# Vector-engine order of the tail: when the third sample tile's output stage runs relative to the last tile's interaction work

A Trainium2 kernel in raw Bass, reviewed for correctness before it was run.

## The reference

~~~python
import numpy as np
import jax
import jax.numpy as jnp
def _softmax(x, axis=-1):
    return jax.nn.softmax(x, axis=axis)
def _gelu(x):
    return jax.nn.gelu(x, approximate=True)
def _silu(x):
    return jax.nn.silu(x)
def _sigmoid(x):
    return jax.nn.sigmoid(x)
def _layernorm(x, axis=-1, eps=1e-05):
    m = jnp.mean(x, axis=axis, keepdims=True)
    v = jnp.var(x, axis=axis, keepdims=True)
    return (x - m) / jnp.sqrt(v + eps)
def _scatter_add(tgt, idx, src, axis=0):
    return tgt.at[idx].add(src)
def _segment_sum(src, seg, n):
    return jax.ops.segment_sum(src, seg, n)
kernel_name = 'mk_dlrm_tower_d1_rec_r8_9a555a'
def setup_inputs(seed: int=0):
    np.random.seed(seed)
    _w = jnp.asarray
    def _rec_inputs():
        import jax
        import jax.numpy as jnp
        _tk = jax.random.key(seed)
        ids = jnp.stack([jax.random.randint(jax.random.fold_in(_tk, 200 + f), (512,), 0, v, jnp.int32) for f, v in enumerate([125000, 1000, 12500, 12500, 1250, 1000, 1250, 12500, 1000, 1000, 1000, 1250, 1000, 1000, 1000, 12500, 1000, 12500, 1250, 1000, 1250, 12500, 12500, 1250, 1250, 1000])], axis=1)
        tbl_0 = 0.05 * jax.random.normal(jax.random.fold_in(_tk, 500 + 0), (125000, 128), jnp.float32)
        tbl_1 = 0.05 * jax.random.normal(jax.random.fold_in(_tk, 500 + 1), (1000, 128), jnp.float32)
        tbl_2 = 0.05 * jax.random.normal(jax.random.fold_in(_tk, 500 + 2), (12500, 128), jnp.float32)
        tbl_3 = 0.05 * jax.random.normal(jax.random.fold_in(_tk, 500 + 3), (12500, 128), jnp.float32)
        tbl_4 = 0.05 * jax.random.normal(jax.random.fold_in(_tk, 500 + 4), (1250, 128), jnp.float32)
        tbl_5 = 0.05 * jax.random.normal(jax.random.fold_in(_tk, 500 + 5), (1000, 128), jnp.float32)
        tbl_6 = 0.05 * jax.random.normal(jax.random.fold_in(_tk, 500 + 6), (1250, 128), jnp.float32)
        tbl_7 = 0.05 * jax.random.normal(jax.random.fold_in(_tk, 500 + 7), (12500, 128), jnp.float32)
        tbl_8 = 0.05 * jax.random.normal(jax.random.fold_in(_tk, 500 + 8), (1000, 128), jnp.float32)
        tbl_9 = 0.05 * jax.random.normal(jax.random.fold_in(_tk, 500 + 9), (1000, 128), jnp.float32)
        tbl_10 = 0.05 * jax.random.normal(jax.random.fold_in(_tk, 500 + 10), (1000, 128), jnp.float32)
        tbl_11 = 0.05 * jax.random.normal(jax.random.fold_in(_tk, 500 + 11), (1250, 128), jnp.float32)
        tbl_12 = 0.05 * jax.random.normal(jax.random.fold_in(_tk, 500 + 12), (1000, 128), jnp.float32)
        tbl_13 = 0.05 * jax.random.normal(jax.random.fold_in(_tk, 500 + 13), (1000, 128), jnp.float32)
        tbl_14 = 0.05 * jax.random.normal(jax.random.fold_in(_tk, 500 + 14), (1000, 128), jnp.float32)
        tbl_15 = 0.05 * jax.random.normal(jax.random.fold_in(_tk, 500 + 15), (12500, 128), jnp.float32)
        tbl_16 = 0.05 * jax.random.normal(jax.random.fold_in(_tk, 500 + 16), (1000, 128), jnp.float32)
        tbl_17 = 0.05 * jax.random.normal(jax.random.fold_in(_tk, 500 + 17), (12500, 128), jnp.float32)
        tbl_18 = 0.05 * jax.random.normal(jax.random.fold_in(_tk, 500 + 18), (1250, 128), jnp.float32)
        tbl_19 = 0.05 * jax.random.normal(jax.random.fold_in(_tk, 500 + 19), (1000, 128), jnp.float32)
        tbl_20 = 0.05 * jax.random.normal(jax.random.fold_in(_tk, 500 + 20), (1250, 128), jnp.float32)
        tbl_21 = 0.05 * jax.random.normal(jax.random.fold_in(_tk, 500 + 21), (12500, 128), jnp.float32)
        tbl_22 = 0.05 * jax.random.normal(jax.random.fold_in(_tk, 500 + 22), (12500, 128), jnp.float32)
        tbl_23 = 0.05 * jax.random.normal(jax.random.fold_in(_tk, 500 + 23), (1250, 128), jnp.float32)
        tbl_24 = 0.05 * jax.random.normal(jax.random.fold_in(_tk, 500 + 24), (1250, 128), jnp.float32)
        tbl_25 = 0.05 * jax.random.normal(jax.random.fold_in(_tk, 500 + 25), (1000, 128), jnp.float32)
        _rk = jax.random.fold_in(_tk, 7)
        r_dense_x = -0.000514642 + 1.00011 * jax.random.normal(jax.random.fold_in(_rk, 101), (512, 128), jnp.float32)
        W_top1 = 0.0456912 * jax.random.normal(jax.random.fold_in(_tk, 801), (479, 512), jnp.float32)
        W_top2 = 0.0441942 * jax.random.normal(jax.random.fold_in(_tk, 802), (512, 256), jnp.float32)
        W_top3 = 0.0625 * jax.random.normal(jax.random.fold_in(_tk, 803), (256, 1), jnp.float32)
        b_top1 = jnp.zeros((512,), jnp.float32)
        b_top2 = jnp.zeros((256,), jnp.float32)
        return (r_dense_x, ids, tbl_0, tbl_1, tbl_2, tbl_3, tbl_4, tbl_5, tbl_6, tbl_7, tbl_8, tbl_9, tbl_10, tbl_11, tbl_12, tbl_13, tbl_14, tbl_15, tbl_16, tbl_17, tbl_18, tbl_19, tbl_20, tbl_21, tbl_22, tbl_23, tbl_24, tbl_25, W_top1, b_top1, W_top2, b_top2, W_top3)
    r_dense_x, ids, tbl_0, tbl_1, tbl_2, tbl_3, tbl_4, tbl_5, tbl_6, tbl_7, tbl_8, tbl_9, tbl_10, tbl_11, tbl_12, tbl_13, tbl_14, tbl_15, tbl_16, tbl_17, tbl_18, tbl_19, tbl_20, tbl_21, tbl_22, tbl_23, tbl_24, tbl_25, W_top1, b_top1, W_top2, b_top2, W_top3 = _rec_inputs()
    def _L0_rec_setup():
        import jax, jax.numpy as jnp
        import numpy as np
        F = 26
        D = 128
        B = 2048
        _TRIU_I, _TRIU_J = np.triu_indices(F + 1, k=1)
        _TRIU_I = jnp.asarray(_TRIU_I)
        _TRIU_J = jnp.asarray(_TRIU_J)
        key = jax.random.key(seed)
        k1, k2 = jax.random.split(key)
        sparse_x = jax.random.normal(k1, (B, F, D), dtype=jnp.float32)
        dense_x = jax.random.normal(k2, (B, D), dtype=jnp.float32)
        return {'sparse_x': sparse_x, 'dense_x': dense_x}
    _L0_rec_all = _L0_rec_setup()
    _L0_rec_in = {k: v for k, v in _L0_rec_all.items() if k in ()}
    del _L0_rec_all
    return {'r_dense_x': r_dense_x, 'ids': ids, 'tbl_0': tbl_0, 'tbl_1': tbl_1, 'tbl_2': tbl_2, 'tbl_3': tbl_3, 'tbl_4': tbl_4, 'tbl_5': tbl_5, 'tbl_6': tbl_6, 'tbl_7': tbl_7, 'tbl_8': tbl_8, 'tbl_9': tbl_9, 'tbl_10': tbl_10, 'tbl_11': tbl_11, 'tbl_12': tbl_12, 'tbl_13': tbl_13, 'tbl_14': tbl_14, 'tbl_15': tbl_15, 'tbl_16': tbl_16, 'tbl_17': tbl_17, 'tbl_18': tbl_18, 'tbl_19': tbl_19, 'tbl_20': tbl_20, 'tbl_21': tbl_21, 'tbl_22': tbl_22, 'tbl_23': tbl_23, 'tbl_24': tbl_24, 'tbl_25': tbl_25, 'W_top1': W_top1, 'b_top1': b_top1, 'W_top2': W_top2, 'b_top2': b_top2, 'W_top3': W_top3}
def reference(r_dense_x, ids, tbl_0, tbl_1, tbl_2, tbl_3, tbl_4, tbl_5, tbl_6, tbl_7, tbl_8, tbl_9, tbl_10, tbl_11, tbl_12, tbl_13, tbl_14, tbl_15, tbl_16, tbl_17, tbl_18, tbl_19, tbl_20, tbl_21, tbl_22, tbl_23, tbl_24, tbl_25, W_top1, b_top1, W_top2, b_top2, W_top3):
    import jax
    import jax.numpy as jnp
    def _L0_rec_ref(sparse_x, dense_x):
        import jax, jax.numpy as jnp
        import numpy as np
        F = 26
        D = 128
        B = 2048
        _TRIU_I, _TRIU_J = np.triu_indices(F + 1, k=1)
        _TRIU_I = jnp.asarray(_TRIU_I)
        _TRIU_J = jnp.asarray(_TRIU_J)
        combined = jnp.concatenate([sparse_x, dense_x[:, None, :]], axis=1)
        interact = jnp.einsum('bfd,bgd->bfg', combined, combined)
        return interact[:, _TRIU_I, _TRIU_J]
    e = jnp.stack([tbl_0[ids[:, 0]], tbl_1[ids[:, 1]], tbl_2[ids[:, 2]], tbl_3[ids[:, 3]], tbl_4[ids[:, 4]], tbl_5[ids[:, 5]], tbl_6[ids[:, 6]], tbl_7[ids[:, 7]], tbl_8[ids[:, 8]], tbl_9[ids[:, 9]], tbl_10[ids[:, 10]], tbl_11[ids[:, 11]], tbl_12[ids[:, 12]], tbl_13[ids[:, 13]], tbl_14[ids[:, 14]], tbl_15[ids[:, 15]], tbl_16[ids[:, 16]], tbl_17[ids[:, 17]], tbl_18[ids[:, 18]], tbl_19[ids[:, 19]], tbl_20[ids[:, 20]], tbl_21[ids[:, 21]], tbl_22[ids[:, 22]], tbl_23[ids[:, 23]], tbl_24[ids[:, 24]], tbl_25[ids[:, 25]]], axis=1)
    z = _L0_rec_ref(e, r_dense_x)
    z = z.reshape(z.shape[0], -1)
    h = jnp.concatenate([z, r_dense_x], axis=1)
    h = jnp.maximum(h @ W_top1 + b_top1, 0.0)
    h = jnp.maximum(h @ W_top2 + b_top2, 0.0)
    y = h @ W_top3
    return y
_drawn_inputs = setup_inputs
def setup_inputs(seed=0):
    import zlib
    import numpy as np
    out = dict(_drawn_inputs(seed))
    spreads = {'b_top1': (0.0, 0.1), 'b_top2': (0.0, 0.1)}
    factors = {}
    for name, (base, spread) in spreads.items():
        noise = np.random.default_rng([zlib.crc32(name.encode()), seed]).standard_normal(out[name].shape)
        drawn = base * np.exp(spread * noise) if base else spread * noise
        out[name] = jnp.asarray(drawn.astype(out[name].dtype))
    for name, factor in factors.items():
        out[name] = (out[name] * factor).astype(out[name].dtype)
    return out
~~~

## The kernel before

This version passed the check below.

~~~python
from contextlib import ExitStack
import concourse.bass as bass
from concourse import mybir
P = 128
B = 512
D = 128
NTAB = 26
F = NTAB + 1
DENSE = NTAB
PAIRS = F * (F - 1) // 2
N1, N2 = 512, 256
TILES = B // P
S = 32
SLOTS = P // S
BANK = 512
HALF = S // 2
C1, C2 = N1 // P, N2 // P
LOOKUP = [1, 5, 8, 9, 10, 12, 13, 14, 16, 19, 25]
NL = len(LOOKUP)
FULL = 9
LATER_T = 1
VOC = 1000
VC = 8
VK = VOC // VC
VM = VK // 16 * 16
VD = 3
ACHUNKS = [2, 2, 3, 2, 2, 3, 2, 3, 2, 2, 2]
ABEFORE = [sum(ACHUNKS[:_k]) for _k in range(NL + 1)]
AWAY = 3
RAW = 3
WARM = [3, 3]
LOC = VC // 2
ROWB = 3
RUN = 2
GATHER = [f for f in range(NTAB) if f not in LOOKUP] + LOOKUP[FULL:]
NGA = len(GATHER)
ORDER = GATHER + LOOKUP[:FULL] + [DENSE]
SLOT_OF = {f: n for n, f in enumerate(ORDER)}
GROUPS = [[4, 4, 4, 3, 2], [4, 4, 4, 3], [4, 4, 4, 3], [4, 4, 4, 2, 1]]
GROUP_AT = [(_t, _g, sum(GROUPS[_t][:_g]), _m) for _t in range(TILES) for _g, _m in enumerate(GROUPS[_t])]
FIRST = [sum(len(_g) for _g in GROUPS[:_t]) for _t in range(TILES + 1)]
GROUPS_AFTER = {2: [0], 3: [1], 4: [2], 5: [3], 6: [4], 7: [5], 8: [6]}
LEAD = 29
def first_tile(k):
    return 0 if k < FULL else LATER_T
FI = F - 1
GSIZE = [3, 3, 3, 3, 3, 3, 4, 4]
GFROM = [sum(GSIZE[:_g]) for _g in range(len(GSIZE))]
GPITCH = [_a + _m for _a, _m in zip(GFROM, GSIZE)]
GAT = [sum(_m * _p for _m, _p in zip(GSIZE[:_g], GPITCH)) for _g in range(len(GSIZE) + 1)]
ZC = 3
ZK = GAT[-1] // ZC
assert ZK * ZC == GAT[-1] and ZK <= P and sum(GSIZE) == FI
AHALF = 5
JPART = [0, GFROM[2], GFROM[AHALF], FI]
def pair_rows():
    row = {(a, b): a * (2 * F - a - 1) // 2 + b - a - 1 for a in range(F) for b in range(a + 1, F)}
    out = [None] * (ZC * P)
    for g, size in enumerate(GSIZE):
        for m in range(size):
            j = GFROM[g] + m + 1
            for i in range(j):
                c, n = divmod(GAT[g] + m * GPITCH[g] + i, ZK)
                out[c * P + n] = row[tuple(sorted((ORDER[i], ORDER[j])))]
    return out
def build(nc, denseT_in, ids, ids_lookup, tables, W1, W2, b1, b2w3_in, y):
    fp32 = mybir.dt.float32
    fp32r = mybir.dt.float32r
    u32 = mybir.dt.uint32
    i32 = mybir.dt.int32
    i16 = mybir.dt.int16
    ALU = mybir.AluOpType
    ACT = mybir.ActivationFunctionType
    with ExitStack() as ctx:
        def sb(name, shape, dt=fp32):
            return ctx.enter_context(nc.sbuf_tensor(name, shape, dt))
        def ps(name, shape):
            return ctx.enter_context(nc.psum_tensor(name, shape, fp32))
        def sem(name):
            return ctx.enter_context(nc.semaphore(name))
        ids_sb = sb("ids_sb", [P, TILES, NTAB], i32)
        ids_bc = sb("ids_bc", [P, NL, B], i16)
        rows = sb("rows", [P, ROWB, NGA, D])
        ident = sb("ident", [P, P])
        ident_r = sb("ident_r", [P, P], fp32r)
        vnr_i = sb("vnr_i", [P, VC], i32)
        ids_r = sb("ids_r", [P, TILES], fp32r)
        vnr = sb("vnr", [P, VC])
        table_raw = sb("table_raw", [VK, RAW, VC, D])
        table_hi = sb("table_hi", [VK, 2, VC, D], fp32r)
        table_lo = sb("table_lo", [VK, 2, VC, D], fp32r)
        onehot = sb("onehot", [VK, 2, VC, B], fp32r)
        away = sb("away", [VK, 2, AWAY, B])
        featT = sb("featT", [P, TILES, P // RUN, F, RUN])
        denseT = sb("denseT", [P, TILES, P])
        gramT = sb("gramT", [P, FI, S])
        z = sb("z", [P, 2, GAT[-1]])
        zT = sb("zT", [P, ZC, 2, P])
        w1 = sb("w1", [P, ZC + 1, N1])
        w2 = sb("w2", [P, C1, N2])
        b1c = sb("b1c", [P, C1])
        b2w3 = sb("b2w3", [P, 2, N2])
        h1T = sb("h1T", [P, 2, C1, P])
        h2b = sb("h2b", [P, N2])
        h2w = sb("h2w", [P, N2])
        y_sb = sb("y_sb", [P, TILES])
        ps_tp = [ps(f"ps_tp{i}", [P, 4, P]) for i in range(2)]
        ps_gram = ps("ps_gram", [P, 2, BANK])
        ps_z = ps("ps_z", [P, BANK // P, P])
        ps_h1 = [ps(f"ps_h1{i}", [P, TILES, P]) for i in range(2)]
        ps_h2_bank = ps("ps_h2", [P, BANK])
        vnr_ps = ps_z[0:VK, BANK // P - 1, 0:VC]
        last_z = [ps_tp[0][:, 0, :], ps_z[:, 1, :], ps_gram[:, 0, 0:P]]
        ps_h2 = [ps_h2_bank[:, 0:N2]] * (TILES - 1) + [ps_tp[1][:, 0:2, :].rearrange("p a b -> p (a b)")]
        first_half = [ps_h1[1][:, 0:TILES // 2, :].rearrange("d t p -> d (t p)"),
                      ps_tp[1][:, 0:TILES // 2, :].rearrange("d t p -> d (t p)")]
        table_bank = [ps_gram[:, k % 2, :] for k in range(FULL)] + [
            ps_h2_bank, ps_h1[1][:, :, :].rearrange("d t p -> d (t p)")]
        ids_in = sem("ids_in")
        bc_in = [sem(f"bc_in_{k}") for k in range(1, NL)]
        ids_r_ready = sem("ids_r_ready")
        first_ids = sem("first_ids")
        dense_in = sem("dense_in")
        dense_used = sem("dense_used")
        w1_in = sem("w1_in")
        w1_dense_in = sem("w1_dense_in")
        w2_in = sem("w2_in")
        small_in = sem("small_in")
        raw_in = [sem(f"raw_in_{i}") for i in range(RAW)]
        ident_zero = sem("ident_zero")
        ident_ready = sem("ident_ready")
        ident_r_ready = sem("ident_r_ready")
        vnr_ready = sem("vnr_ready")
        vnr_copied = sem("vnr_copied")
        rows_in = [[sem(f"rows_in_{t}_{g}") for g in range(len(GROUPS[t]))] for t in range(TILES)]
        hi_done = sem("hi_done")
        lo_done = sem("lo_done")
        onehot_dve = sem("onehot_dve")
        first_onehot = sem("first_onehot")
        away_done = sem("away_done")
        warm_done = sem("warm_done")
        onehot_act = sem("onehot_act")
        table_done = sem("table_done")
        table_used = sem("table_used")
        group_done = sem("group_done")
        group_used = sem("group_used")
        gram_done = sem("gram_done")
        gramT_done = sem("gramT_done")
        z_done = sem("z_done")
        z_act = sem("z_act")
        ztp_done = sem("ztp_done")
        zT_done = sem("zT_done")
        ztp_last = sem("ztp_last")
        zT_act = sem("zT_act")
        zT_dve = sem("zT_dve")
        h1_done = sem("h1_done")
        h1_relu = sem("h1_relu")
        h2_done = sem("h2_done")
        h2_biased = sem("h2_biased")
        y_ready = sem("y_ready")
        y_out = sem("y_out")
        def square(g):
            return gramT[:, GFROM[g]:GFROM[g] + GSIZE[g], 0:GPITCH[g]]
        def packed(t, g):
            return z[:, t % 2, GAT[g]:GAT[g + 1]].rearrange("p (j i) -> p j i", i=GPITCH[g])
        def ids_of(k):
            return ids_bc[0:VK, k, first_tile(k) * P:B]
        def h1_of(t, n):
            if t < TILES - 1:
                return ps_h1[t % 2][:, n, :]
            return ps_h1[1 - n // (C1 // 2)][:, n % (C1 // 2), :]
        block = ctx.enter_context(nc.Block())
        @block.sync
        def _(sp):
            def load_table(k):
                src = tables[LOOKUP[k]].rearrange("(k c) d -> k c d", c=VC)
                if k >= RAW:
                    sp.wait_ge(hi_done, k - RAW + 1)
                    sp.wait_ge(lo_done, 2 * (k - RAW + 1))
                sp.dma_start(table_raw[0:VM, k % RAW], src[0:VM]).then_inc(raw_in[k % RAW], 16)
                sp.dma_start(table_raw[VM:VK, k % RAW], src[VM:VK]).then_inc(raw_in[k % RAW], 16)
            def spread_ids(k):
                sp.dma_start(ids_bc[:, k, :], ids_lookup[:, k, :]).then_inc(bc_in[k - 1], 16)
            def load_w1(c):
                sp.dma_start(w1[:, c, :], W1[:, c, :]).then_inc(w1_in, 16)
            def load_w2(c):
                sp.dma_start(w2[:, 2 * c:2 * c + 2, :], W2[:, 2 * c:2 * c + 2, :]).then_inc(w2_in, 16)
            sp.dma_start(ids_sb[:, :, :], ids.rearrange("(p t) f -> p t f", t=TILES)).then_inc(ids_in, 16)
            load_table(0)
            spread_ids(1)
            load_table(1)
            spread_ids(2)
            load_table(2)
            spread_ids(3)
            load_table(3)
            spread_ids(4)
            for k in range(RAW + 1, NL):
                load_table(k)
                if k < NL - 1:
                    spread_ids(k + 1)
                if k == RAW + 1:
                    sp.dma_start(denseT[:, :, :], denseT_in.rearrange("d (t p) -> d t p", p=P)).then_inc(dense_in, 16)
                if k == RAW + 2:
                    sp.dma_start(w1[:, ZC, :], W1[:, ZC, :]).then_inc(w1_dense_in, 16)
            for c in range(ZC):
                load_w1(c)
            sp.dma_start(b1c[:, :], b1).then_inc(small_in, 16)
            for c in range(C1 // 2):
                load_w2(c)
            sp.dma_start(b2w3[:, :, :].rearrange("p a n -> p (a n)"), b2w3_in.broadcast_to([P, 2 * N2])).then_inc(small_in, 16)
            sp.wait_ge(y_ready, TILES)
            with nc.allow_non_contiguous_dma(reason="four results of a sample row are 16 bytes"):
                sp.dma_start(y.rearrange("(p t) o -> p (t o)", t=TILES), y_sb[:, :]).then_inc(y_out, 16)
            sp.wait_ge(y_out, 16)
        @block.gpsimd
        def _(pool):
            nc.gpsimd.memset(ident[:, :], 0.0).then_inc(ident_zero, 1)
            nc.gpsimd.iota(vnr_i[:, :], pattern=[[1, VC]], base=0, channel_multiplier=VC).then_inc(vnr_ready, 1)
            pool.wait_ge(ident_zero, 1)
            nc.gpsimd.affine_select(out=ident[:, :], in_=ident[:, :], compare_op=ALU.not_equal, fill=1.0,
                                    base=0, pattern=[[-1, P]], channel_multiplier=1).then_inc(ident_ready, 1)
            pool.wait_ge(ids_in, 16)
            for t in range(TILES):
                if t >= ROWB:
                    pool.wait_ge(group_done, FIRST[t - ROWB + 1])
                for g, count in enumerate(GROUPS[t]):
                    at = sum(GROUPS[t][:g])
                    for n in range(at, at + count):
                        f = GATHER[n]
                        nc.gpsimd.indirect_dma_start(
                            out=rows[:, t % ROWB, n, :], out_offset=None, in_=tables[f],
                            in_offset=bass.IndirectOffsetOnAxis(ap=ids_sb[:, t, f:f + 1].bitcast(u32), axis=0),
                        ).then_inc(rows_in[t][g], 16)
        @block.tensor
        def _(pe):
            def keep_busy(count):
                for _ in range(count):
                    nc.tensor.matmul(ps_h1[0][:, 0:ZC, :], ident_r[:, :],
                                     ident_r[:, :].rearrange("k (o p) -> k o p", o=1).broadcast_to([P, ZC, P]),
                                     start=True, stop=True)
            def lead_in(count):
                for n in range(count):
                    at = n % SLOTS * S
                    nc.tensor.matmul(ps_h1[0][at:at + FI, 0, 0:FI], ident[:, 0:FI], ident[:, 0:FI],
                                     start=True, stop=True, tile_position=(0, at))
            def broadcast_first_ids():
                pe.wait_ge(ids_r_ready, 1)
                for bank, tiles in zip(first_half + [ps_h2_bank], [range(TILES // 2), range(TILES // 2, TILES), range(TILES)]):
                    for n, t in enumerate(tiles):
                        last = nc.tensor.matmul(bank[:, n * P:(n + 1) * P], ids_r[:, t:t + 1].broadcast_to([P, P]),
                                                ident_r[:, :], start=True, stop=True)
                    last.then_inc(first_ids, 1)
            def lookup(k):
                if 2 <= k < FULL:
                    pe.wait_ge(table_used, k - 1)
                at = first_tile(k) * P
                pe.wait_ge(hi_done, k + 1)
                for n in range(2 * VC):
                    part, c = (n // VC, n % VC) if k == 0 else (n % 2, n // 2)
                    if c in (0, VD) and part == 0:
                        pe.wait_ge(*((first_onehot, 2 * (c // VD + 1)) if k == 0 else (onehot_dve, 2 * k + c // VD - 1)))
                    if c == VC - ACHUNKS[k] and part == 0:
                        pe.wait_ge(onehot_act, k + 1)
                    if c in (0, LOC) and part == 1:
                        pe.wait_ge(lo_done, 2 * k + c // LOC + 1)
                    last = nc.tensor.matmul(table_bank[k][:, at:B], (table_hi, table_lo)[part][:, k % 2, c, :],
                                            onehot[:, k % 2, c, at:B], start=n == 0, stop=n == 2 * VC - 1)
                last.then_inc(table_done, 1)
            def transpose_group(n):
                t, g, at, m = GROUP_AT[n]
                if n >= 2:
                    pe.wait_ge(group_used, n - 1)
                pe.wait_ge(rows_in[t][g], 16 * m)
                for k in range(m):
                    last = nc.tensor.transpose(ps_tp[n % 2][:, k, :], rows[:, t % ROWB, at + k, :], ident[:, :])
                last.then_inc(group_done, 1)
            def gram(t, bank):
                if bank == 0:
                    pe.wait_ge(group_used, FIRST[t + 1])
                    pe.wait_ge(table_used, FULL if t < LATER_T else NL)
                    pe.wait_ge(dense_used, 1 if t == 0 else 2)
                    if t >= 1:
                        pe.wait_ge(gramT_done, t)
                for k in range(HALF):
                    for s in range(SLOTS):
                        p = s * S + bank * HALF + k
                        last = nc.tensor.matmul(ps_gram[s * S:s * S + FI, bank, k * FI:(k + 1) * FI], featT[:, t, p // RUN, 0:FI, p % RUN],
                                                featT[:, t, p // RUN, 1:F, p % RUN], start=True, stop=True, tile_position=(0, s * S))
                last.then_inc(gram_done, 1)
            def transpose_z(t):
                pe.wait_ge(z_done, t + 1)
                if t >= 1:
                    pe.wait_ge(zT_done, t)
                for c in range(ZC):
                    last = nc.tensor.transpose(ps_z[0:ZK, c, :], z[:, t % 2, c * ZK:(c + 1) * ZK], ident[:, :])
                last.then_inc(ztp_done, 1)
            def transpose_last_z(c):
                t = TILES - 1
                if c == 0:
                    pe.wait_ge(z_act, AHALF)
                else:
                    pe.wait_ge(z_done, t + c)
                if c == 1:
                    pe.wait_ge(zT_done, t)
                nc.tensor.transpose(last_z[c][0:ZK], z[:, t % 2, c * ZK:(c + 1) * ZK], ident[:, :]).then_inc(ztp_last, 1)
            def layer1_dense(t, columns=range(C1)):
                if t == 0:
                    pe.wait_ge(dense_in, 16)
                    pe.wait_ge(w1_dense_in, 16)
                elif t == 1:
                    pe.wait_ge(table_used, NL)
                elif 2 <= t < TILES - 1 or columns[-1] < C1 // 2:
                    pe.wait_ge(h1_relu, C1 * (t - 1))
                elif t == TILES - 1:
                    pe.wait_ge(h1_relu, C1 * t)
                for n in columns:
                    nc.tensor.matmul(h1_of(t, n), w1[:, ZC, n * P:(n + 1) * P], denseT[:, t, :],
                                     start=n == 0 or t == TILES - 1 and n == C1 // 2, stop=False)
            def layer1_pairs(t, c, columns=range(C1)):
                for n in columns:
                    last = nc.tensor.matmul(h1_of(t, n), w1[0:ZK, c, n * P:(n + 1) * P], zT[0:ZK, c, t % 2, :],
                                            start=False, stop=c == ZC - 1 and n == columns[-1])
                if c == ZC - 1:
                    last.then_inc(h1_done, 1)
            def pairs(t):
                if t == 0:
                    pe.wait_ge(w1_in, 16 * ZC)
                pe.wait_ge(zT_done, t + 1)
                for c in range(ZC):
                    layer1_pairs(t, c)
            def layer2(t):
                if t == 0:
                    pe.wait_ge(w2_in, 16 * C1 // 2)
                elif t < TILES - 1:
                    pe.wait_ge(y_ready, t)
                for c in range(C1):
                    pe.wait_ge(h1_relu, C1 * t + c + 1)
                    last = nc.tensor.matmul(ps_h2[t], h1T[:, t % 2, c, :], w2[:, c, :],
                                            start=c == 0 and t < TILES - 1, stop=c == C1 - 1)
                last.then_inc(h2_done, 1)
            def bias_last():
                pe.wait_ge(group_used, FIRST[TILES])
                nc.tensor.matmul(ps_h2[TILES - 1], ident[:, :], b2w3[:, 0, :], start=True, stop=False)
            pe.wait_ge(ident_r_ready, 1)
            keep_busy(WARM[0])
            broadcast_first_ids()
            keep_busy(WARM[1])
            pe.wait_ge(ident_ready, 1)
            lead_in(LEAD)
            for k in range(FULL):
                lookup(k)
                for n in GROUPS_AFTER.get(k, []):
                    transpose_group(n)
            layer1_dense(0)
            gram(0, 0)
            lookup(FULL)
            gram(0, 1)
            lookup(FULL + 1)
            transpose_group(FIRST[2] - 2)
            transpose_group(FIRST[2] - 1)
            transpose_z(0)
            layer1_dense(1)
            gram(1, 0)
            pairs(0)
            gram(1, 1)
            transpose_group(FIRST[2])
            transpose_group(FIRST[2] + 1)
            layer2(0)
            transpose_group(FIRST[2] + 2)
            transpose_group(FIRST[2] + 3)
            transpose_z(1)
            layer1_dense(2)
            gram(2, 0)
            transpose_group(FIRST[3])
            pairs(1)
            gram(2, 1)
            layer2(1)
            transpose_group(FIRST[3] + 1)
            transpose_z(2)
            pe.wait_ge(zT_done, TILES - 1)
            for c in range(ZC):
                layer1_pairs(2, c)
                transpose_group(FIRST[3] + 2 + c)
            t = TILES - 1
            gram(t, 0)
            layer1_dense(t, range(C1 // 2))
            layer1_dense(t, range(C1 // 2, C1))
            bias_last()
            gram(t, 1)
            layer2(t - 1)
            for c in range(ZC):
                transpose_last_z(c)
                if c == 1:
                    pe.wait_ge(zT_act, 1)
                    layer1_pairs(t, 0)
            for c in range(1, ZC):
                pe.wait_ge(zT_dve, c)
                for half in range(2):
                    layer1_pairs(t, c, range(half * C1 // 2, (half + 1) * C1 // 2))
            layer2(t)
        @block.scalar
        def _(act):
            def split_hi(k):
                act.wait_ge(raw_in[k % RAW], 32 * (k // RAW + 1))
                if k >= 2:
                    act.wait_ge(table_done, k - 1)
                nc.scalar.copy(table_hi[:, k % 2], table_raw[:, k % RAW]).then_inc(hi_done, 1)
            def write_away(k, chunks):
                act.wait_ge(*((first_ids, 3) if k == 0 else (bc_in[k - 1], 16)))
                if k >= 2:
                    act.wait_ge(onehot_act, k - 1)
                at = first_tile(k) * P
                for a in chunks:
                    c = VC - ACHUNKS[k] + a
                    nc.scalar.activation(away[:, k % 2, a, at:B], ps_h2_bank[0:VK, :] if k == 0 else ids_of(k), ACT.Abs,
                                         scale=-1.0, bias=vnr[0:VK, c:c + 1]).then_inc(away_done, 1)
            def write_onehot(k):
                if k >= 2:
                    act.wait_ge(table_done, k - 1)
                at = first_tile(k) * P
                act.wait_ge(away_done, ABEFORE[k + 1])
                nc.scalar.activation(onehot[:, k % 2, VC - ACHUNKS[k]:VC, at:B], away[:, k % 2, 0:ACHUNKS[k], at:B], ACT.Relu,
                                     scale=-1.0, bias=1.0).then_inc(onehot_act, 1)
            def copy_table(k):
                t = first_tile(k)
                act.wait_ge(table_done, k + 1)
                nc.scalar.copy(featT[:, t:TILES, :, SLOT_OF[LOOKUP[k]], :].rearrange("d t p r -> d (t p) r"),
                               table_bank[k][:, t * P:B].rearrange("d (p r) -> d p r", r=RUN)).then_inc(table_used, 1)
            def copy_dense(tiles):
                act.wait_ge(dense_in, 16)
                nc.scalar.copy(featT[:, tiles, :, SLOT_OF[DENSE], :].rearrange("d t p r -> d (t p) r"),
                               denseT[:, tiles, :].rearrange("d t (p r) -> d (t p) r", r=RUN)).then_inc(dense_used, 1)
            def copy_group(n):
                t, g, at, m = GROUP_AT[n]
                act.wait_ge(group_done, n + 1)
                nc.scalar.copy(featT[:, t, :, at:at + m, :].rearrange("d p f r -> d f p r"),
                               ps_tp[n % 2][:, 0:m, :].rearrange("d f (p r) -> d f p r", r=RUN)).then_inc(group_used, 1)
            def relu1(t):
                if t == 0:
                    act.wait_ge(small_in, 32)
                for n in range(C1):
                    if n == 0:
                        act.wait_ge(h1_done, t + 1)
                    elif n == C1 // 2 and t == TILES - 1:
                        act.wait_ge(h1_done, t + 2)
                    nc.scalar.activation(h1T[:, t % 2, n, :], h1_of(t, n), ACT.Relu,
                                         bias=b1c[:, n:n + 1]).then_inc(h1_relu, 1)
            act.wait_ge(vnr_copied, 1)
            nc.scalar.activation(away[:, 0, 0, 0:VC], vnr[0:VK, :], ACT.Abs).then_inc(warm_done, 1)
            act.wait_ge(warm_done, 1)
            write_away(0, range(1))
            split_hi(0)
            write_away(0, range(1, ACHUNKS[0]))
            write_onehot(0)
            write_away(1, range(ACHUNKS[1]))
            split_hi(1)
            for k in range(1, FULL):
                write_onehot(k)
                if k < FULL - 1:
                    write_away(k + 1, range(ACHUNKS[k + 1]))
                    split_hi(k + 1)
                copy_table(k - 1)
                for n in GROUPS_AFTER.get(k - 1, []):
                    copy_group(n)
                if k == FULL - 1:
                    copy_dense(slice(0, 1))
            copy_table(FULL - 1)
            split_hi(FULL)
            for n in GROUPS_AFTER[FULL - 1]:
                copy_group(n)
            write_away(FULL, range(ACHUNKS[FULL]))
            write_onehot(FULL)
            write_away(FULL + 1, range(ACHUNKS[FULL + 1]))
            split_hi(FULL + 1)
            write_onehot(FULL + 1)
            copy_table(FULL)
            copy_dense(slice(1, TILES))
            copy_table(FULL + 1)
            for n in range(FIRST[2] - 2, FIRST[2]):
                copy_group(n)
            relu1(0)
            for n in range(FIRST[2], FIRST[3] + 1):
                copy_group(n)
            relu1(1)
            for n in range(FIRST[3] + 1, FIRST[4]):
                copy_group(n)
            relu1(2)
            t = TILES - 1
            act.wait_ge(ztp_done, t - 1)
            for g in range(AHALF):
                act.wait_ge(gramT_done, t + (1 if g < 2 else 2))
                nc.scalar.copy(packed(t, g), square(g)).then_inc(z_act, 1)
            act.wait_ge(ztp_last, 1)
            act.wait_ge(h1_done, t - 1)
            nc.scalar.copy(zT[0:ZK, 0, t % 2, :], last_z[0][0:ZK]).then_inc(zT_act, 1)
            relu1(t)
        @block.vector
        def _(dve):
            def split_lo(k, c):
                dve.wait_ge(hi_done, k + 1)
                if k >= 2:
                    dve.wait_ge(table_done, k - 1)
                nc.vector.tensor_tensor(table_lo[:, k % 2, c:c + LOC], table_raw[:, k % RAW, c:c + LOC],
                                        table_hi[:, k % 2, c:c + LOC].bitcast(fp32), ALU.subtract).then_inc(lo_done, 1)
            def write_onehot(k, c):
                dve.wait_ge(bc_in[k - 1], 16)
                if k >= 2:
                    dve.wait_ge(table_done, k - 1)
                at = first_tile(k) * P
                end = VD if c == 0 else VC - ACHUNKS[k]
                part = [VK, end - c, B - at]
                nc.vector.tensor_tensor(
                    onehot[:, k % 2, c:end, at:B],
                    ids_of(k).rearrange("k (o b) -> k o b", o=1).broadcast_to(part),
                    vnr_ps[:, c:end].rearrange("k (c o) -> k c o", o=1).broadcast_to(part),
                    ALU.is_equal).then_inc(onehot_dve, 1)
            def write_first_onehot(c, half):
                end = VD if c == 0 else VC - ACHUNKS[0]
                part = [VK, end - c, B // 2]
                dve.wait_ge(first_ids, half + 1)
                nc.vector.tensor_tensor(
                    onehot[:, 0, c:end, half * B // 2:(half + 1) * B // 2],
                    first_half[half][0:VK, :].rearrange("k (o b) -> k o b", o=1).broadcast_to(part),
                    vnr[0:VK, c:end].rearrange("k (c o) -> k c o", o=1).broadcast_to(part),
                    ALU.is_equal).then_inc(first_onehot, 1)
            def table(k):
                write_onehot(k, 0)
                split_lo(k, 0)
                write_onehot(k, VD)
                split_lo(k, LOC)
            def transpose_gram(t, low=0, high=FI):
                dve.wait_ge(gram_done, 2 * (t + 1))
                if t >= 1:
                    dve.wait_ge(z_done, t)
                nc.vector.transpose(gramT[:, low:high, :],
                                    ps_gram[:, :, 0:HALF * FI].rearrange("p b (q j) -> p j b q", j=FI)[:, low:high]
                                    ).then_inc(gramT_done, 1)
            def pack_pairs(t, groups=range(len(GSIZE))):
                dve.wait_ge(gramT_done, t + (3 if t == TILES - 1 else 1))
                if t >= 2:
                    dve.wait_ge(ztp_done, t - 1)
                for g in groups:
                    last = nc.vector.tensor_copy(packed(t, g), square(g))
                last.then_inc(z_done, 1)
            def copy_zT(t):
                dve.wait_ge(ztp_done, t + 1)
                if t >= 2:
                    dve.wait_ge(h1_done, t - 1)
                nc.vector.tensor_copy(zT[0:ZK, :, t % 2, :], ps_z[0:ZK, 0:ZC, :]).then_inc(zT_done, 1)
            def copy_last_zT(c):
                t = TILES - 1
                dve.wait_ge(ztp_last, c + 1)
                dve.wait_ge(h1_done, t - 1)
                nc.vector.tensor_copy(zT[0:ZK, c, t % 2, :], last_z[c][0:ZK]).then_inc(zT_dve, 1)
            def finish(t):
                dve.wait_ge(h2_done, t + 1)
                if t == 0:
                    dve.wait_ge(small_in, 32)
                src = ps_h2[t]
                if t < TILES - 1:
                    if t >= 1:
                        dve.wait_ge(y_ready, t)
                    nc.vector.tensor_tensor(h2b[:, :], ps_h2[t], b2w3[:, 0, :], ALU.add).then_inc(h2_biased, 1)
                    dve.wait_ge(h2_biased, t + 1)
                    src = h2b[:, :]
                nc.vector.scalar_tensor_tensor(h2w[:, :], src, 0.0, b2w3[:, 1, :], op0=ALU.max, op1=ALU.mult,
                                               accum_out=y_sb[:, t:t + 1]).then_inc(y_ready, 1)
            dve.wait_ge(vnr_ready, 1)
            nc.vector.tensor_copy(vnr[:, :], vnr_i[:, :]).then_inc(vnr_copied, 1)
            nc.vector.tensor_copy(vnr_ps, vnr_i[0:VK, :]).then_inc(vnr_copied, 1)
            dve.wait_ge(ident_ready, 1)
            nc.vector.tensor_copy(ident_r[:, :], ident[:, :]).then_inc(ident_r_ready, 1)
            dve.wait_ge(ids_in, 16)
            nc.vector.tensor_copy(ids_r[:, :], ids_sb[:, :, LOOKUP[0]]).then_inc(ids_r_ready, 1)
            dve.wait_ge(vnr_copied, 2)
            for c in (0, VD):
                for half in range(2):
                    write_first_onehot(c, half)
            split_lo(0, 0)
            split_lo(0, LOC)
            for k in range(1, FULL):
                table(k)
            for k in range(FULL, NL):
                write_onehot(k, 0)
                write_onehot(k, VD)
                split_lo(k, 0)
                split_lo(k, LOC)
            transpose_gram(0)
            pack_pairs(0)
            copy_zT(0)
            transpose_gram(1)
            pack_pairs(1)
            finish(0)
            copy_zT(1)
            transpose_gram(2)
            pack_pairs(2)
            copy_zT(2)
            finish(1)
            finish(2)
            for low, high in zip(JPART, JPART[1:]):
                transpose_gram(TILES - 1, low, high)
            pack_pairs(TILES - 1, range(AHALF, AHALF + 2))
            pack_pairs(TILES - 1, range(AHALF + 2, len(GSIZE)))
            copy_last_zT(1)
            copy_last_zT(2)
            finish(TILES - 1)
_INS = ["denseT", "ids", "ids_lookup"] + [f"tbl_{i}" for i in range(NTAB)] + ["W1", "W2", "b1", "b2w3"]
def kernel(**inputs):
    import numpy as _np
    import concourse.bacc as _bacc
    from concourse import mybir as _mybir
    from concourse.bass_utils import run_bass_kernel_spmd as _run
    a = {name: _np.ascontiguousarray(value) for name, value in inputs.items()}
    a["denseT"] = a["r_dense_x"].reshape(P, TILES, D).transpose(2, 1, 0).reshape(D, B)
    by_feature = a["ids"].reshape(P, TILES, NTAB).transpose(2, 1, 0)[_np.array(LOOKUP)]
    low = _np.ascontiguousarray(by_feature).view(_np.int16).reshape(1, NL, B, 2)[:, :, :, 0]
    a["ids_lookup"] = _np.broadcast_to(low, (P, NL, B))
    rows = pair_rows()
    w1 = _np.zeros(((ZC + 1) * P, N1), _np.float32)
    kept = _np.array([n for n, r in enumerate(rows) if r is not None])
    w1[kept] = a["W_top1"][_np.array([r for r in rows if r is not None])]
    w1[ZC * P:] = a["W_top1"][PAIRS:]
    a["W1"] = w1.reshape(ZC + 1, P, N1).transpose(1, 0, 2)
    a["W2"] = a["W_top2"].reshape(C1, P, N2).transpose(1, 0, 2)
    a["b1"] = a["b_top1"].reshape(C1, P).T
    a["b2w3"] = _np.concatenate([a["b_top2"], a["W_top3"][:, 0]]).reshape(1, 2 * N2)
    nc = _bacc.Bacc("TRN2", target_bir_lowering=False, num_devices=1)
    arrays, aps = {}, []
    for name in _INS:
        x = _np.ascontiguousarray(a[name])
        arrays[f"in_{name}"] = x
        aps.append(nc.dram_tensor(f"in_{name}", x.shape, _mybir.dt.from_np(x.dtype), kind="ExternalInput").ap())
    y = nc.dram_tensor("out_y", (B, 1), _mybir.dt.float32, kind="ExternalOutput").ap()
    build(nc, aps[0], aps[1], aps[2], aps[3:3 + NTAB], *aps[3 + NTAB:], y)
    r = _run(nc, [arrays], core_ids=[0])
    return r.results[0]["out_y"]
~~~

## The change

The change shortens the critical path at the end of the kernel. The Vector engine used to finish tile 2 (bias, ReLU, weighted sum) before touching the last tile's Gram blocks, so it waited for `layer2(2)` while `gram(3, 1)` was already done. `finish(TILES - 2)` now runs after `copy_last_zT(2)`, in the time when PE and ACT work on the last tile's layers 1 and 2. Since `finish(2)` and `finish(3)` are now adjacent and share `h2w`, the wait on `y_ready` is taken for every tile from 1 on.

~~~diff
--- before.py
+++ after.py
@@ -556,11 +556,11 @@
                 dve.wait_ge(h2_done, t + 1)
                 if t == 0:
                     dve.wait_ge(small_in, 32)
                 src = ps_h2[t]
+                if t >= 1:
+                    dve.wait_ge(y_ready, t)
                 if t < TILES - 1:
-                    if t >= 1:
-                        dve.wait_ge(y_ready, t)
                     nc.vector.tensor_tensor(h2b[:, :], ps_h2[t], b2w3[:, 0, :], ALU.add).then_inc(h2_biased, 1)
                     dve.wait_ge(h2_biased, t + 1)
                     src = h2b[:, :]
                 nc.vector.scalar_tensor_tensor(h2w[:, :], src, 0.0, b2w3[:, 1, :], op0=ALU.max, op1=ALU.mult,
@@ -595,15 +595,15 @@
             transpose_gram(2)
             pack_pairs(2)
             copy_zT(2)
             finish(1)
-            finish(2)
             for low, high in zip(JPART, JPART[1:]):
                 transpose_gram(TILES - 1, low, high)
             pack_pairs(TILES - 1, range(AHALF, AHALF + 2))
             pack_pairs(TILES - 1, range(AHALF + 2, len(GSIZE)))
             copy_last_zT(1)
             copy_last_zT(2)
+            finish(TILES - 2)
             finish(TILES - 1)
 _INS = ["denseT", "ids", "ids_lookup"] + [f"tbl_{i}" for i in range(NTAB)] + ["W1", "W2", "b1", "b2w3"]
 def kernel(**inputs):
     import numpy as _np
~~~

## The check

The check is the build for the chip, then a run in the instruction-level simulator with its race detector on. The run must end, and the outputs must be finite and agree with the reference within bounds. The ways it can end:

A. it passes
B. a data race: two accesses to the same memory (SBUF, PSUM or DRAM) that nothing orders, a PSUM bank conflict among them
C. a semaphore race: a wait that different increments can meet, or an increment or clear that is not ordered with a wait and can change what the wait sees
D. deadlock or hang: instructions wait on each other for ever, whether the build finds the cycle, the simulator stops, or the run times out
E. NaN or inf turns up in an output or on the way
F. wrong values: finite, but they differ from the reference by more than the check allows
G. a read of memory that was never written or still holds another tile's data, or an access out of bounds
H. the build refuses the kernel: no space, an operand or instruction that the hardware rules do not allow, or a check of the builder such as low-precision accumulation
I. the chip stops the program with an error

## The review, before the run

Only the DVE stream changes. Two questions follow: what did the old place of `finish(2)` order for others, and what does the new place collide with?

**`h2w` and `h2b` (DVE only).**
- Both final `scalar_tensor_tensor` instructions write all of `h2w`, now almost back to back. The Trainium skill's page "VectorE: DVE Perf Modes" warns that the drain between Vector instructions does not make same-engine dependencies safe.
- The hoisted `dve.wait_ge(y_ready, t)` makes `finish(3)` wait for `y_ready` 3, which is `finish(2)`'s own increment.
- `h2b` is rewritten by `finish(2)` after its wait for `y_ready` 2, which covers `finish(1)`'s read. The read of `h2b` follows `dve.wait_ge(h2_biased, t + 1)`, so 3, and `h2_biased` gets exactly three increments.
- Each tile writes its own `y_sb` column. SP waits for `y_ready` 4, the total.

**PSUM lifetime of `ps_h2[2]`.** The result now stays in `ps_h2_bank` much longer.
- PE work after `layer2(2)` writes these places: `last_z` in `ps_tp[0]`, `ps_z` and `ps_gram` bank 0; `h1_of(3, n)` in `ps_h1`; and `layer2(3)` into `ps_tp[1]`.
- None of these is `ps_h2_bank`. Its other users, the id broadcast and `table_bank[9]`, are long finished.
- So there is no overwrite and no bank collision with the late read. `finish(3)` reads `ps_tp[1]` after `h2_done` 4.

**Ordering lost by the move.** DVE used to hold `h2_done` 3, and so `relu1(2)` and `gram(3, 1)`, before the last transposes. Each later instruction has its own wait:
- `transpose_gram(3, …)` waits for `gram_done` 8 (both banks of four tiles) and `z_done` 3, which covers `pack_pairs(2)` reading `gramT`. ACT reads `gramT` only for the last tile.
- The three transposes write j ranges 0–6, 6–15 and 15–26. ACT starts groups 0–1 at `gramT_done` 4 and groups 2–4 at 5.
- `pack_pairs(3, …)` waits for `gramT_done` 6 and `ztp_done` 2, the last PE read of `z[:, 1]`. DVE packs groups 5–7 and ACT groups 0–4, so the ranges are disjoint.
- `copy_last_zT(c)` waits for `ztp_last` c+1 and for `h1_done` 2, the last read of `zT[…, 1, :]`.
- PE writes `ps_gram` for `last_z[2]` only after `z_done` 5, which follows all three transposes. It writes `ps_z` after `zT_done` 3.
- `relu1(2)` reads `ps_h1[0]` and `b1c` and writes `h1T[:, 0]`, none of which DVE uses.

**Deadlock.** PE waits for `y_ready` only in `layer2(1)` (1) and `layer2(2)` (2). `finish(0)` and `finish(1)` still precede the tail.
- PE runs `gram(3,0)`, `gram(3,1)`, `layer2(2)`, then `transpose_last_z`. DVE's transposes need only the grams.
- `transpose_last_z(0)` needs `z_act` 5, which ACT can reach from `gramT_done` 5. c=1 and c=2 need `z_done` 4 and 5, from the two `pack_pairs` calls.
- `copy_last_zT` supplies `zT_dve` 1 and 2. Then `relu1(3)` and `layer2(3)` run.
- No instruction that must precede `finish(2)` waits for `y_ready` 3, so no cycle is formed.

**Semaphore counts.** `h2_done` is raised only by PE, in tile order. If it already reads 4 when `finish(2)` asks for 3, the third increment still came from `layer2(2)`. `y_ready` is raised only by DVE, still in order 0, 1, 2, 3. Nothing is cleared.

**Numerics and operands.** Same instructions, slices and dtypes. `finish(3)` still takes its bias from `bias_last()` in PSUM. `b2w3` is covered on DVE by `small_in` 32 in `finish(0)`.

**Least trusted place.** The adjacent pair `finish(2)`, `finish(3)` on `h2w`: without the hoisted wait it would be a write-after-write with nothing between. The new line closes it.

Chances: A 95%, B 2%, C 1%, D 1%, E 0.2%, F 0.4%, G 0.2%, H 0.1%, I 0.1%.

Forecast: A.

## The result

The version passed the check.

## An earlier try

An earlier version of this change failed with a data race:

~~~text
RaceCondition: Single-core race (core 0)
WRITE(h2w) without proper synchronization with prior op WRITE(h2w) which is DVE instruction #94, but this WRITE is only synchronized with DVE instructions through #93.
Prior Instruction I-1792 : DVE TensorScalarPtr wait:S[h2_biased]>=3 out=[dt.float32@h2w_set:[[256, 128], [1, 256]], dt.float32@y_sb_set+2:[[4, 128], [1, 1]]] in=[dt.float32@h2b_set:[[256, 128], [1, 256]], 0, dt.float32@b2w3_set+256:[[512, 128], [1, 256]]] op0=AluOpType.max reverse0=False op1=AluOpType.mult reverse1=False apply_transpose=False is_tensor_scalar_addr=False is_scalar_tensor_tensor=True is_tensor_tensor_scan=False negate_second_output=False  update:S[y_ready]++1
Current Instruction I-1794 : DVE TensorScalarPtr wait:S[h2_done]>=4 out=[dt.float32@h2w_set:[[256, 128], [1, 256]], dt.float32@y_sb_set+3:[[4, 128], [1, 1]]] in=[dt.float32@ps_tp1_set:[[512, 128], [1, 256]], 0, dt.float32@b2w3_set+256:[[512, 128], [1, 256]]] op0=AluOpType.max reverse0=False op1=AluOpType.mult reverse1=False apply_transpose=False is_tensor_scalar_addr=False is_scalar_tensor_tensor=True is_tensor_tensor_scan=False negate_second_output=False  update:S[y_ready]++1
~~~

From that version to this one:

~~~diff
--- before.py
+++ after.py
@@ -557,9 +557,9 @@
                 if t == 0:
                     dve.wait_ge(small_in, 32)
                 src = ps_h2[t]
+                if t >= 1:
+                    dve.wait_ge(y_ready, t)
                 if t < TILES - 1:
-                    if t >= 1:
-                        dve.wait_ge(y_ready, t)
                     nc.vector.tensor_tensor(h2b[:, :], ps_h2[t], b2w3[:, 0, :], ALU.add).then_inc(h2_biased, 1)
                     dve.wait_ge(h2_biased, t + 1)
                     src = h2b[:, :]
~~~

## Which parts matter

Each of these was run through the same check:

- the change without its part at lines 560 to 562 (from `if t < TILES - 1:`) of the kernel before: failed with a data race ("RaceCondition: Single-core race (core 0) / WRITE(h2w) without proper synchronization with prior op WRITE(h2w) which is DVE instruction #94, but this WRITE is only synchronized with DVE instructions through #93. / Prior Instruction I-1792 : DVE TensorScalarPtr wait:S[h2_biased]>=3 out=[dt.float32@h2w_set:[[256, 128], [1, 256]], dt.float32@y_sb_set+2:[[4, 128], [1, 1]]] in=[dt.float32@h2b_set:[[256, 128], [1, 256]], 0, dt.float32@b2w3_set+256:[[512, 128], [1, 256]]] op0=AluOpType.max reverse0=False op1=AluOpType.mult reverse1=False apply_transpose=False is")
- the change without its part at lines 599 to 599 (from `finish(2)`) of the kernel before: failed with a data race ("RaceCondition: Single-core race (core 0) / READ(h2b) without proper synchronization with prior op WRITE(h2b) which is DVE instruction #95, but this READ is only synchronized with DVE instructions through #92. / Prior Instruction I-1795 : DVE TensorTensor wait:S[y_ready]>=2 out=[dt.float32@h2b_set:[[256, 128], [1, 256]]] in=[dt.float32@ps_h2_set:[[512, 128], [1, 256]], dt.float32@b2w3_set:[[512, 128], [1, 256]]] op=AluOpType.add  update:S[h2_biased]++1")
- the change without its part at lines 606 to 606 (from `finish(TILES - 1)`) of the kernel before: deadlocked ("DeadlockException: Deadlock detected! / simulate(): machine quiescent with 6 timeline(s) still parked — deadlock: /   core 0 I-111: parked on SemWait { wait: SyncWait { sync_type: semaphore, id: 169, ant_name: Some("y_ready"), wait_mode: sem_ge_imm, wait_value: Some(4), wait_reg: None }, receive_overhead_ns: 0 }")

## Why

The change moves `finish(2)` from before the last tile's Gram transposes to just before `finish(3)`. Two things have to hold: `finish(3)` must be ordered behind `finish(2)`, and nothing may have depended on the old place.

**`h2w`, written by both.** Both tiles' `scalar_tensor_tensor` write all of `h2w[:, :]`. The hoisted `dve.wait_ge(y_ready, t)` makes `finish(3)` wait for 3. Only DVE raises `y_ready`, once per tile, so 3 is `finish(2)`'s own increment.

The earlier try and the run without lines 560 to 562, which are the same code, settle that an ordering is needed here. Both report `WRITE(h2w)` of DVE #94 against a writer "only synchronized with DVE instructions through #93". The columns `y_sb_set+2` and `y_sb_set+3` identify tiles 2 and 3.

A count of the DVE stream agrees:
- 50 instructions for setup and lookups;
- 34 up to the end of `finish(1)`;
- three transposes, three packs and two `copy_last_zT` copies, which end at 92;
- `finish(2)`'s add as 93 and its multiply as 94.

`dve.wait_ge(h2_biased, t + 1)` covers 93. Nothing covered 94.

**Why the old order needed no such wait.** There, `finish(2)` came before the three transposes. `pack_pairs(3)` then waits for `gramT_done` 6, raised by the third of them. The detector's "through #" wording suggests that such a wait also covers every earlier DVE instruction. That is a reading of the message, together with the pass of the old version.

**`h2b`.** `finish(2)` overwrites it after `y_ready` 2, which covers `finish(1)`'s read, and reads it after `h2_biased` 3. That works because each tile's add runs once.

The run that kept the old `finish(2)` as well ran the add twice. The second add is #95 by the same count, and its reader's `h2_biased` 3 had already been met by the first. The detector reported `READ(h2b)` against #95, synchronized only through #92. This shows the fault of a duplicate, not of the old place.

**The `y_ready` total.** SP issues the output DMA after `sp.wait_ge(y_ready, TILES)`. In the run without `finish(TILES - 2)`, DVE's `finish(1)` leaves `y_ready` at 2. `finish(3)` then waits for 3 ahead of its own increment, the only one left. SP waits for 4; the tool names that wait. The other parked timelines are not named.

A wait of `t + 1` in place of `t` would stop DVE already in `finish(1)`, before its own increment (not run).

**`ps_h2_bank`.** Tile 2's sums now stay there through the tail. Later PE work writes `ps_tp`, `ps_z`, `ps_gram` and `ps_h1`. `layer2(3)` writes `ps_tp[1]`, so nothing overwrites them.

**The moved transposes.** They no longer follow `h2_done` 3, but keep their own `gram_done` 8 and `z_done` 3. PE waits for `y_ready` only up to 2, which `finish(1)` supplies before the tail, so no cycle forms.

**Not settled.** No timing is shown, so a shorter tail is not shown either. No code reads `h2w`; only the accumulated column of `y_sb` is used. The two failures on `h2w` therefore show an ordering violation, not a wrong result.

## On a chip

The Trainium skill's page on VectorE perf modes says the drain between Vector instructions does not make a same-engine read-after-write safe; it gives no measurement for two writes to the same scratch, so how a chip would treat the unguarded pair is open. That the late read of `ps_h2_bank` meets no PE write in its bank rests on the code's choice of tensors. No chip run and no timing are shown.

## The review in hindsight

The review was right, and the deciding step was "The hoisted `dve.wait_ge(y_ready, t)` makes `finish(3)` wait for `y_ready` 3, which is `finish(2)`'s own increment." It named that pair as the least trusted place and said that without the wait it would be "a write-after-write with nothing between". The earlier try and the run without that part failed exactly there.

Its counts also held up: "exactly three increments" of `h2_biased` is the property that the duplicated `finish(2)` broke, and the `y_ready` total of 4 is what SP was parked on in the deadlocked run.

Small gaps remain. It cited the skill page for same-engine dependencies in general, while the page speaks of read-after-write. It asked what the old place had ordered, but did not say what separated the two `h2w` writes before the move, for instance `pack_pairs(3)` waiting for `gramT_done` 6. It also did not remark that no code reads `h2w`.

## What to carry to other kernels

When a call is moved so that two uses of one scratch buffer become adjacent on an engine, look for the wait that used to stand between them; it may have belonged to unrelated work. Program order on the Vector engine did not satisfy the race detector here, even for a scratch buffer that nothing reads. A move also has to keep each increment exactly once: a duplicate let a counted wait pass on an older increment, and an omission parked the final wait.
